# A change to a kernel

A Trainium2 kernel in raw Bass. Each change is traced through the code before it is run; then its result is given, and at the end why.

## The inputs

From the reference program:

~~~python
kernel_name = 'mk_perceiver_d1_seqx_r2_c8b27d'
~~~

The reference program's inputs, by name, type and shape:

~~~text
x: float32 [1, 512, 512]
ctx_1024: float32 [1, 8192, 512]
fside_BxSxS2_0: float32 [1, 512, 8192]
L0_xattn_Wq: float32 [512, 512]
L0_xattn_bq: float32 [512]
L0_xattn_Wk: float32 [512, 512]
L0_xattn_bk: float32 [512]
L0_xattn_Wv: float32 [512, 512]
L0_xattn_bv: float32 [512]
L0_xattn_beta_risk: float32 []
L0_xattn_beta_prio: float32 []
L0_xattn_beta_impl: float32 []
L0_attn_W_qkv: float32 [1536, 512]
L0_attn_b_qkv: float32 [1536]
L0_ffn_gate_w: float32 [8, 512]
L0_ffn_experts_gate_up: float32 [8, 1408, 512]
L0_ffn_experts_down: float32 [8, 512, 704]
L0_ffn_shared_gate_w: float32 [1408, 512]
L0_ffn_shared_up_w: float32 [1408, 512]
L0_ffn_shared_down_w: float32 [512, 1408]
L0_ffn_shared_expert_gate_w: float32 [1, 512]
~~~

## The kernel

This version passes the check below. Parts that the changes do not touch are left out, as marked.

~~~python
from contextlib import ExitStack
import concourse.bass as bass
from concourse import mybir
F32 = mybir.dt.float32
F32R = mybir.dt.float32r
ALU = mybir.AluOpType
ACT = mybir.ActivationFunctionType
AX_X = mybir.AxisListType.X
P = 128
D = 512
S = 512
T = 8192
KC = D // P
ST = S // P
CT = T // P
U = 4
E = 8
NI = 704
SH = 11
ET = 6
HALF = NI - (ET - 1) * P
CAP = 256
MORE = 3
NU = E + MORE
# ... lines 25 to 27 left out
SCALE = float(D) ** -0.5
NEG = -1.0e30
HL = 3
# ... lines 31 to 37 left out
def perceiver_layer(nc, x_in, stream1, ctx_in, wq_in, wk_in, wv_in, wqkv_in, gate_in, shared_in, full_in,
                    half_up_in, half_down_in,
                    cols_in, bv_in, bqkv_in, betas_in, out):
    with ExitStack() as scope:
        KB = 1024
        base = 16512
        def at(name, shape, dt, kb):
            return nc.alloc_sbuf_tensor_at(name, shape, dt, offset=base + int(kb * KB))
        def sem(name):
            return scope.enter_context(nc.semaphore(name))
        x = at("x", [P, ST, D], F32, 0)
        ident = at("ident", [P, P], F32, 8)
        ones = at("ones", [P, P], F32, 8.5)
        causal = at("causal", [P, P], F32, 9)
        lower = at("lower", [P, E * E], F32, 9.5)
        gate = at("gate", [P, KC, E + 1], F32, 9.75)
        cols = at("cols", [P, 20], F32, 10)
# ... lines 55 to 59 left out
        mcol = at("mcol", [P, ST], F32, 10.40625)
        nbias = at("nbias", [P, ST], F32, 10.4375)
# ... lines 62 to 71 left out
        qk_hi = at("qk_hi", [P, KC, S], F32R, 12)
        qk_lo = at("qk_lo", [P, KC, S], F32R, 20)
        runmax = at("runmax", [P, S], F32, 28)
        shift = at("shift", [P, S], F32, 30)
        ring1 = at("ring1", [P, U, 2, D], F32, 32)
        ring2 = at("ring2", [P, R2, 2, D], F32, 48)
        c_hi = at("c_hi", [P, 2, D], F32R, 68)
# ... lines 79 to 85 left out
        att = at("att", [P, CT, S], F32, 76)
        qb = at("qb", [P, S], F32, 204)
        wq_hi = at("wq_hi", [P, KC, D], F32R, 76)
        wq_lo = at("wq_lo", [P, KC, D], F32R, 84)
        wk_hi = at("wk_hi", [P, KC, D], F32R, 92)
        wk_lo = at("wk_lo", [P, KC, D], F32R, 100)
        wq = at("wq", [P, KC, D], F32, 116)
        wk = at("wk", [P, KC, D], F32, 124)
# ... lines 94 to 106 stand in the diff
        late = at("late", [P, LATE, D], F32, 76)
        late_h = at("late_h", [P, LATE, D], F32R, 108)
        late_l = at("late_l", [P, LATE, D], F32R, 140)
        ln = at("ln", [P, ST, D], F32, 174)
        lnT_hi = at("lnT_hi", [P, KC, S], F32R, 182)
        lnT_lo = at("lnT_lo", [P, KC, S], F32R, 64)
        cT_hi = at("cT_hi", [P, KC, S], F32R, 190)
        cT_lo = at("cT_lo", [P, KC, S], F32R, 56)
# ... lines 115 to 141 left out
        before = at("before", [P, P], F32, 202.5)
# ... lines 143 to 148 left out
        more = at("more", [P, 1], mybir.dt.int32, 66.125)
        which = at("which", [P, MORE], mybir.dt.int32, 66.1875)
        over = at("over", [P, E], F32, 66.25)
        over_rank = at("over_rank", [P, E], F32, 66.375)
        over_hot = at("over_hot", [P, MORE, E], F32, 66.5)
        which32 = at("which32", [P, MORE], F32, 66.625)
        slot_row = at("slot_row", [P, CAP], F32, 67)
        gate_diag = at("gate_diag", [P, ST, P], F32, 68)
# ... lines 157 to 163 stand in the diff
        ring2_full = [sem(f"ring2_full{s}") for s in range(R2)]
        raw_full = [sem(f"raw_full{s}") for s in range(RAW)]
        pool_step, dve_step = sem("pool_step"), sem("dve_step")
        consts_ready = sem("consts_ready")
        var_ready, std_ready, ln_ready = sem("var_ready"), sem("std_ready"), sem("ln_ready")
        lnT_psum, lnT_ready = sem("lnT_psum"), sem("lnT_ready")
        wqhi_ready, wqlo_ready, wkhi_ready, wklo_ready = sem("wqhi_ready"), sem("wqlo_ready"), sem("wkhi_ready"), sem("wklo_ready")
# ... lines 171 to 177 stand in the diff
        shifted, exp_done, p_hi_ready, p_lo_ready, summed = sem("shifted"), sem("exp_done"), sem("p_hi_ready"), sem("p_lo_ready"), sem("summed")
        hi2_ready, lo2_ready, pv_done = sem("hi2_ready"), sem("lo2_ready"), sem("pv_done")
        sum_psum, cT_even, cT_odd, o_psum = sem("sum_psum"), sem("cT_even"), sem("cT_odd"), sem("o_psum")
        sum_read = sem("sum_read")
        qkv_psum, qk2_ready, v_ready = sem("qkv_psum"), sem("qk2_ready"), sem("v_ready")
        sc_psum, nbias_ready, probs_ready, pT_psum, pT_ready, y_psum = sem("sc_psum"), sem("nbias_ready"), sem("probs_ready"), sem("pT_psum"), sem("pT_ready"), sem("y_psum")
        split3_ready, logit_psum, logit_ready, gexp_ready = sem("split3_ready"), sem("logit_psum"), sem("logit_ready"), sem("gexp_ready")
        taken_ready, place_psum, gate_ready, turned_psum, turned_ready = sem("taken_ready"), sem("place_psum"), sem("gate_ready"), sem("turned_psum"), sem("turned_ready")
        iota_ready, more_ready, wb_psum, wb_ready = sem("iota_ready"), sem("more_ready"), sem("wb_psum"), sem("wb_ready")
        t_hi_ready, t_lo_ready, pick_ready = sem("t_hi_ready"), sem("t_lo_ready"), sem("pick_ready")
        gather_hi_psum, gather_lo_psum, xg_hi_ready, xg_lo_ready = sem("gather_hi_psum"), sem("gather_lo_psum"), sem("xg_hi_ready"), sem("xg_lo_ready")
        place_b_psum, back_ready, own_ready = sem("place_b_psum"), sem("back_ready"), sem("own_ready")
        y_hi_ready, y_lo_ready, scatter_psum, added = sem("y_hi_ready"), sem("y_lo_ready"), sem("scatter_psum"), sem("added")
        down_hi_ready, down_lo_ready = sem("down_hi_ready"), sem("down_lo_ready")
        whi_ready, wlo_ready, g_psum, u_psum = sem("whi_ready"), sem("wlo_ready"), sem("g_psum"), sem("u_psum")
        silu_done, prod_done, hhi_ready, h_ready, down_done = sem("silu_done"), sem("prod_done"), sem("hhi_ready"), sem("h_ready"), sem("down_done")
        def first_tile(e):
            return e * ET + SH
        block = scope.enter_context(nc.Block())
        @block.sync
# ... lines 198 to 205 stand in the diff
                for s in range(U):
                    sp.wait_ge(att_ready, g * U + (s - U + 1 + SB))
                    sp.dma_start(ring1[:, s, :, :], stream1[g * U + s]).then_inc(ring1_full[s], 16)
            for s in range(R2):
                sp.dma_start(ring2[:, s, :, :], ctx_in[s]).then_inc(ring2_full[s], 16)
            def refill2(first, last):
                with sp.Fori(first, last) as g:
                    for s in range(R2):
                        sp.wait_ge(lo2_ready, g * R2 + (s - R2 + 1))
                        sp.dma_start(ring2[:, s, :, :], ctx_in[g * R2 + s]).then_inc(ring2_full[s], 16)
            refill2(1, 4)
            sp.wait_ge(exp_done, 6)
            sp.dma_start(late[:, 0:3 * KC, :], wqkv_in.rearrange("p k (j c) -> p (k j) c", c=D)).then_inc(wqkv_loaded, 16)
            sp.wait_ge(exp_done, 8)
            sp.dma_start(late[:, 3 * KC:LATE, :], wv_in).then_inc(wv_loaded, 16)
            refill2(4, CT // 2 // R2)
            sp.wait_ge(late_lo, LATE)
            sp.wait_ge(sum_psum, 1)
            for n in range(SH):
                if n >= RAW:
                    sp.wait_ge(down_lo_ready, n - RAW + 1)
                sp.dma_start(raw[:, n % RAW, :, :], shared_in[n]).then_inc(raw_full[n % RAW], 16)
            def unit(e, expert_):
                for j in range(ET):
                    slot = (SH + j) % RAW
                    sp.wait_ge(down_lo_ready, e * ET + (SH + j - RAW + 1))
                    if j < ET - 1:
                        sp.dma_start(raw[:, slot, :, :], full_in[expert_ * (ET - 1) + j]).then_inc(raw_full[slot], 16)
                    else:
                        sp.dma_start(raw[:, slot, 0, :], half_up_in[expert_]).then_inc(raw_full[slot], 16)
                        sp.dma_start(raw[0:HALF, slot, 1, :], half_down_in[expert_]).then_inc(raw_full[slot], 16)
            with sp.Fori(0, E) as e:
                unit(e, e)
            sp.wait_ge(more_ready, 1)
            extra = sp.value_load(more[0:1, 0:1], min_val=0, max_val=MORE)
            for m in range(MORE):
                with sp.If(extra > m):
                    unit(E + m, sp.value_load(which[0:1, m:m + 1], min_val=0, max_val=E - 1))
            for st in range(ST):
                sp.wait_ge(added, extra * ST + (E * ST + st + 1))
                sp.dma_start(out[st * P:(st + 1) * P, :], x[:, st, :]).then_inc(out_stored, 16)
            sp.wait_ge(out_stored, 16 * ST)
        @block.gpsimd
        def _(pool):
            steps = [0]
            def step(ins):
                steps[0] += 1
                ins.then_inc(pool_step, 1)
                pool.wait_ge(pool_step, steps[0])
            step(pool.memset(ident[:, :], 0.0))
            step(pool.affine_select(out=ident[:, :], in_=ident[:, :], compare_op=ALU.not_equal, fill=1.0,
                                    base=0, pattern=[[-1, P]], channel_multiplier=1))
            step(pool.memset(ones[:, :], 1.0))
            step(pool.memset(causal[:, :], 0.0))
            step(pool.affine_select(out=causal[:, :], in_=causal[:, :], compare_op=ALU.is_ge, fill=NEG,
                                    base=0, pattern=[[-1, P]], channel_multiplier=1))
            step(pool.memset(lower[:, :], 1.0))
# ... lines 263 to 273 stand in the diff
                    pool.tensor_tensor(c_lo[:, s % 2, :], ring1[:, s, 0, :], c_hi[:, s % 2, :].bitcast(F32),
                                       ALU.subtract).then_inc(lo1_ready, 1)
            def low_parts(n, slot, w_slot_):
                pool.wait_ge(whi_ready, n + 1)
                pool.tensor_tensor(w_lo[:, w_slot_, 0:2, :], raw[:, slot, 0:2, :], w_hi[:, w_slot_, 0:2, :].bitcast(F32),
                                   ALU.subtract).then_inc(wlo_ready, 1)
                pool.wait_ge(down_hi_ready, n + 1)
                pool.tensor_tensor(w_lo[:, w_slot_, 2, :], raw[:, slot, 2, :], w_hi[:, w_slot_, 2, :].bitcast(F32),
                                   ALU.subtract).then_inc(down_lo_ready, 1)
# ... lines 283 to 292 left out
            with pool.Fori(0, pool.value_load(more[0:1, 0:1], min_val=0, max_val=MORE) + E) as e:
                for j in range(ET - 1):
                    low_parts(e * ET + (SH + j), (SH + j) % RAW, (SH + j) % HL)
                slot, w = (SH + ET - 1) % RAW, (SH + ET - 1) % HL
                pool.wait_ge(whi_ready, e * ET + (SH + ET))
                pool.tensor_tensor(w_lo[:, w, 0, :], raw[:, slot, 0, :], w_hi[:, w, 0, :].bitcast(F32),
                                   ALU.subtract).then_inc(wlo_ready, 1)
                pool.wait_ge(down_hi_ready, e * ET + (SH + ET))
                pool.tensor_tensor(w_lo[0:HALF, w, 1, :], raw[0:HALF, slot, 1, :],
# ... lines 302 to 311 stand in the diff
            def evacuate_lnT(n, i, st, to, bank):
                cut = slice(st * P, (st + 1) * P)
# ... lines 314 to 339 stand in the diff
                act.activation(p32[:, s % 2, :, :], att[:, bass.ds((g * R2 + s) * 2, 2), :],
                               ACT.Exp).then_inc(exp_done, 1)
                act.wait_ge(pv_done, g * R2 + (s + 1))
                act.wait_ge(ring2_full[s], g * 16 + 16)
                act.activation(d_hi[:, s % 2, :, :], ring2[:, s, :, :], ACT.Copy).then_inc(hi2_ready, 1)
                act.wait_ge(exp_done, g * R2 + (s + 1))
                act.activation(p_hi[:, s % 2, :, :], p32[:, s % 2, :, :], ACT.Copy).then_inc(p_hi_ready, 1)
            with act.Fori(0, LATE_FROM // R2) as g:
# ... lines 348 to 351 left out
            with act.Fori(LATE_FROM // R2, CT // 2 // R2) as g:
                for s in range(R2):
                    pair(g, s)
                    c = g * R2 + (s - LATE_FROM)
                    act.activation(late_h[:, c, :], late[:, c, :], ACT.Copy).then_inc(late_hi, 1)
            act.wait_ge(pv_done, CT // 2 + 2)
            act.dma_start(bqkv_b[:, :], bqkv_in.to_broadcast([P, D])).then_inc(bqkv_loaded, 16)
            for k in range(0, KC, 2):
                act.activation(cT_hi[:, k, :], ps[:, 4 + k, :], ACT.Copy).then_inc(cT_even, 1)
            root(2, 0, 0)
            root(2, 1, 1)
            root(2, 2, 2)
            evacuate_lnT(2, 0, 0, lnT_hi, 4)
            root(2, 3, 3)
            for st in range(1, ST):
                evacuate_lnT(2, st, st, lnT_hi, 4)
            for j in range(2 * KC):
                act.wait_ge(qkv_psum, ST + j + 1)
                to = (qT if j < KC else kT)[:, j % KC, :]
                act.activation(to, ps[:, (4 + j) % 8, :], ACT.Identity, bias=cols[:, 8 + j:9 + j]).then_inc(qk2_ready, 1)
            def exponentials(n, i):
                w = (i + 1) * P
                act.wait_ge(nbias_ready, n + 1)
                act.activation(probs[:, i, 0:w], ps[:, 4 + i, 0:w], ACT.Exp, bias=nbias[:, i:i + 1], scale=SCALE,
                               accum_out=rowsum[:, i:i + 1]).then_inc(probs_ready, 1)
            def evacuate_pT(n, i):
                w = (i + 1) * P
                act.wait_ge(pT_psum, n + 1)
                act.activation(pT[:, i, 0:w], ps[:, i, 0:w], ACT.Copy).then_inc(pT_ready, 1)
# ... lines 381 to 385 left out
            def high_parts(n, k, fill, half=False):
# ... lines 387 to 389 left out
                if half:
                    act.activation(w_hi[:, w, 0, :], raw[:, slot, 0, :], ACT.Copy).then_inc(whi_ready, 1)
                    act.activation(w_hi[0:HALF, w, 1, :], raw[0:HALF, slot, 1, :], ACT.Copy).then_inc(down_hi_ready, 1)
                else:
                    act.activation(w_hi[:, w, 0:2, :], raw[:, slot, 0:2, :], ACT.Copy).then_inc(whi_ready, 1)
                    act.activation(w_hi[:, w, 2, :], raw[:, slot, 2, :], ACT.Copy).then_inc(down_hi_ready, 1)
# ... lines 396 to 403 left out
            def silu(n, k, width, half=False):
# ... lines 405 to 407 left out
                if half:
                    act.activation(up_half[:, :], ps[HALF:2 * HALF, p, 0:width], ACT.Copy)
# ... lines 410 to 412 left out
            def gathered(e, banks):
                act.wait_ge(gather_hi_psum, e + 1)
                act.activation(xg_hi[:, :, :].rearrange("p k c -> p (k c)"),
                               ps[:, banks:banks + 2, :].rearrange("p a b -> p (a b)"), ACT.Copy).then_inc(xg_hi_ready, 1)
            def output(e):
                act.wait_ge(down_done, e * ET + (SH + ET + CREDIT))
                act.activation(y_hi[:, :, :], ps[:, 2:4, :], ACT.Copy).then_inc(y_hi_ready, 1)
# ... lines 420 to 430 left out
            for n, st in enumerate(DOWN):
                root(3, n, st)
# ... lines 433 to 439 left out
            act.activation(ex[:, :, E], lg[:, :, E], ACT.Exp, scale=-1.0).then_inc(gexp_ready, 1)
            act.activation(t_hi[:, :, :], ln[:, :, :], ACT.Copy).then_inc(t_hi_ready, 1)
            for n in range(SH):
                silu(n, n, S)
                if n == 0:
                    act.wait_ge(wb_psum, 1)
                    act.activation(wb[:, :], ps[:, 7, :], ACT.Copy).then_inc(wb_ready, 1)
# ... lines 447 to 454 left out
            with act.Fori(1, final) as e:
# ... lines 456 to 458 left out
        def _(pe):
            pe.sem_inc(s_psum, 2)
            pe.sem_inc(pv_done, 2)
            pe.sem_inc(down_done, CREDIT)
            def turn_ln(n, i, st, src, bank):
                pe.wait_ge(ln_ready, (n - 1) * ST + i + 1)
                for k in range(KC):
                    mm = pe.transpose(ps[:, bank + st, k * P:(k + 1) * P], src[:, st, k * P:(k + 1) * P],
                                      ident[:, :])
                mm.then_inc(lnT_psum, 1)
            def product(bank, width, lhs, rhs, terms):
                for k in range(terms):
                    mm = pe.matmul(ps[:, bank, 0:width], lhs(k), rhs(k), start=(k == 0), stop=(k == terms - 1))
                return mm
            def split_product(bank, width, lhs, rhs, terms, term_ready=None):
                for k in range(terms):
                    if term_ready is not None:
                        pe.wait_ge(term_ready, k + 1)
                    (lh, ll), (rh, rl) = lhs(k), rhs(k)
                    pe.matmul(ps[:, bank, 0:width], lh, rh, start=(k == 0), stop=False)
                    pe.matmul(ps[:, bank, 0:width], lh, rl, start=False, stop=False)
                    mm = pe.matmul(ps[:, bank, 0:width], ll, rh, start=False, stop=(k == terms - 1))
                return mm
            def both(hi, lo, k, a, b):
                return hi[:, k, a:b], lo[:, k, a:b]
            def open_sums():
                for b in range(4, 8):
                    for q in range(4):
                        pe.matmul(ps[:, b, q * P:(q + 1) * P], zero16[:, :], zero16[:, :], start=(q == 0), stop=False,
                                  skip_group_check=True)
            pe.wait_ge(consts_ready, 1)
            for st in range(ST):
# ... lines 491 to 515 stand in the diff
                    for k in range(KC):
# ... lines 517 to 522 stand in the diff
            mm.then_inc(maxT_psum, 1)
            pe.wait_ge(diag_ready, 1)
# ... lines 525 to 530 stand in the diff
                    m = g * R2 + (s + 1)
                    slot = s % 2
                    def add(a, b):
                        for t in range(2):
                            for d in range(KC):
                                mm = pe.matmul(ps[:, 4 + d, :], a[:, slot, t, d * P:(d + 1) * P], b[:, slot, t, :],
                                               start=False, stop=False, skip_group_check=True)
                        return mm
                    pe.wait_ge(hi2_ready, m)
                    pe.wait_ge(p_hi_ready, m)
                    add(d_hi, p_hi)
                    pe.wait_ge(lo2_ready, m)
                    add(d_lo, p_hi)
                    pe.wait_ge(p_lo_ready, m)
                    add(d_hi, p_lo).then_inc(pv_done, 1)
            pe.wait_ge(summed, CT // 2 + 2)
            for st in range(ST):
                for t in range(2):
                    mm = pe.matmul(ps[:, 3, st:st + 1], expsum[:, t, st * P:(st + 1) * P], ones[:, 0:1],
                                   start=(t == 0), stop=(t == 1))
            mm.then_inc(sum_psum, 1)
# ... lines 552 to 559 left out
            def out_low(st):
                pe.wait_ge(cT_lo_ready, KC)
                for k in range(KC):
                    mm = pe.matmul(ps[:, st, :], cT_lo[:, k, st * P:(st + 1) * P], late_h[:, 3 * KC + k, :],
                                   start=False, stop=(k == KC - 1))
                mm.then_inc(o_psum, 1)
# ... lines 566 to 572 left out
            def value(st):
                pe.wait_ge(lnT_ready, ST + st + 1)
                pe.wait_ge(lnT_lo_ready, ST + st + 1)
                split_product(st, D, lambda k: both(lnT_hi, lnT_lo, k, st * P, (st + 1) * P),
                              lambda k: both(late_h, late_l, 3 * k + 2, 0, D), KC).then_inc(qkv_psum, 1)
# ... lines 578 to 582 left out
            for j in range(2 * KC):
                if j >= KC:
                    pe.wait_ge(v_ready, j - KC + 1)
                split_product((4 + j) % 8, S,
                              lambda k: both(late_h, late_l, 3 * k + j // KC, j % KC * P, (j % KC + 1) * P),
                              lambda k: both(lnT_hi, lnT_lo, k, 0, S), KC).then_inc(qkv_psum, 1)
# ... lines 589 to 592 left out
            def turn_probs(n, i):
                pe.wait_ge(probs_ready, n + 1)
                for k in range(i + 1):
                    mm = pe.transpose(ps[:, i, k * P:(k + 1) * P], probs[:, i, k * P:(k + 1) * P], ident[:, :])
                mm.then_inc(pT_psum, 1)
# ... lines 598 to 607 left out
            for n, st in enumerate(DOWN):
                pe.wait_ge(lnT_ready, 2 * ST + n + 1)
                for k in range(KC):
                    mm = pe.matmul(ps[:, 4, 16 * st:16 * st + E + 1], ln3T[:, k, st * P:(st + 1) * P], gate[:, k, :],
                                   start=(k == 0), stop=(k == KC - 1))
            mm.then_inc(logit_psum, 1)
# ... lines 614 to 617 left out
            def up_shared(n):
                wait_split(n)
                for part, bank, done in ((0, n % 2, g_psum), (1, 2 + n % 2, u_psum)):
                    split_product(bank, S, lambda k: tuple(w[:, n % HL, part, k * P:(k + 1) * P] for w in (w_hi, w_lo)),
                                  lambda k: both(l_hi, l_lo, k, 0, S), KC).then_inc(done, 1)
            def down_shared(n):
# ... lines 624 to 626 left out
                for st in range(ST):
                    hi, lo = (h[:, n % 2, st * P:(st + 1) * P] for h in (h_hi, h_lo))
                    for a, b in ((hi, w_hi), (hi, w_lo), (lo, w_hi)):
                        mm = pe.matmul(ps[:, 4 + st, :], a, b[:, n % HL, 2, :], start=False, stop=(n == SH - 1),
                                       skip_group_check=True)
                mm.then_inc(down_done, 1)
            def up(e, j):
                k = SH + j
                wait_split(e * ET + k)
                for part in range(1 if j == ET - 1 else 2):
                    out_ = ps[:, k % 2, part * CAP:(part + 1) * CAP]
                    for c in range(KC):
# ... lines 639 to 641 left out
                        mm = pe.matmul(out_, lo, xg_hi[:, c, :], start=False, stop=(c == KC - 1))
                mm.then_inc(g_psum, 1)
            def down(e, j):
# ... lines 645 to 650 left out
                for s in range(2):
                    hi, lo = (h[0:rows_, k % 2, s * P:(s + 1) * P] for h in (h_hi, h_lo))
                    for t, (a, b) in enumerate(((hi, w_hi), (hi, w_lo), (lo, w_hi))):
                        mm = pe.matmul(ps[:, 2 + s, :], a, b[0:rows_, k % HL, part, :], start=(j == 0 and t == 0),
                                       stop=(j == ET - 1 and t == 2))
                mm.then_inc(down_done, 1)
            def gather(e, banks):
                for part, bank, done in ((t_hi, banks, gather_hi_psum), (t_lo, banks + 2, gather_lo_psum)):
                    for k in range(KC):
                        for st in range(ST):
                            mm = pe.matmul(ps[:, bank + k // 2, (k % 2) * CAP:(k % 2 + 1) * CAP],
# ... lines 662 to 664 left out
                    mm.then_inc(done, 1)
# ... lines 666 to 669 left out
            def scatter(e, first_st, last_st):
# ... lines 671 to 673 left out
                for st in range(first_st, last_st):
                    for s in range(2):
                        for part in (y_hi, y_lo):
                            mm = pe.matmul(ps[:, 4 + st, :], back[:, s, st * P:(st + 1) * P], part[:, s, :],
                                           start=(s == 0 and part is y_hi), stop=(s == 1 and part is y_lo))
                    mm.then_inc(scatter_psum, 1)
            def turn_places():
                pe.wait_ge(added, ST)
                for st in range(ST):
                    mm = pe.matmul(ps[0:NU, 4, st * P:(st + 1) * P], place[:, st, :], ident[:, :],
                                   start=True, stop=True)
                mm.then_inc(turned_psum, 1)
# ... lines 686 to 714 left out
            for st in range(ST):
                for q in range(st + 1):
                    pe.matmul(ps[:, 5, st * E:(st + 1) * E], before[:, :] if q == st else ones[:, :], taken[:, q, :],
                              start=(q == 0), stop=(q == st))
            for q in range(ST):
                mm = pe.matmul(ps[:, 5, ST * E:(ST + 1) * E], ones[:, :], taken[:, q, :],
                               start=(q == 0), stop=(q == ST - 1))
            mm.then_inc(place_psum, 1)
            pe.wait_ge(gate_ready, 1)
            pe.matmul(ps[:, 7, :], ones[:, :], gate_diag[:, :, :].rearrange("p t c -> p (t c)"), start=True,
# ... lines 725 to 738 left out
            with pe.Fori(1, final) as e:
# ... lines 740 to 742 left out
        def _(dve):
            steps = [0]
            def step(ins):
                steps[0] += 1
                ins.then_inc(dve_step, 1)
                dve.wait_ge(dve_step, steps[0])
            def moments(st):
                step(dve.bn_stats(stats[:, st, :], x[:, st, :]))
                step(dve.bn_aggr(mv[:, st, :], stats[:, st, :]))
                dve.tensor_scalar(mv[:, st, 1:2], mv[:, st, 1:2], EPS, None, ALU.add).then_inc(var_ready, 1)
            def normalize(n, i, st, to):
                dve.wait_ge(std_ready, (n - 1) * ST + i + 1)
                step(dve.reciprocal(rstd[:, st:st + 1], std[:, st:st + 1]))
                dve.tensor_scalar(to[:, st, :], x[:, st, :], mv[:, st, 0:1], rstd[:, st:st + 1],
                                  ALU.subtract, ALU.mult).then_inc(ln_ready, 1)
# ... lines 758 to 760 left out
            def low_lnT(n, i, st, hi, lo, bank):
                cut = slice(st * P, (st + 1) * P)
                dve.wait_ge(lnT_ready, (n - 1) * ST + i + 1)
                turned = ps[:, bank + st, :].rearrange("p (k c) -> p k c", k=KC)
                dve.tensor_tensor(lo[:, :, cut], turned, hi[:, :, cut].bitcast(F32),
                                  ALU.subtract).then_inc(lnT_lo_ready, 1)
            for st in range(ST):
                dve.wait_ge(x_loaded[st], 16)
                moments(st)
# ... lines 770 to 808 stand in the diff
                    dve.scalar_tensor_tensor(out=att[:, g * U + s, :], in0=ring1[:, s, 1, :], scalar=beta[:, 0:1],
                                             in1=ps[:, s, :], op0=ALU.mult, op1=ALU.add).then_inc(att_ready, 1)
                    dve.wait_ge(att_ready, g * U + (s + 1 + SB))
                    dve.wait_ge(max_done, g * U + (s + 1))
                    dve.tensor_tensor(runmax[:, :], runmax[:, :], att[:, g * U + s, :], ALU.max).then_inc(max_done, 1)
            dve.wait_ge(maxT_psum, 1)
            step(dve.tensor_reduce(mcol[:, :], ps[:, 0, :].rearrange("p (q c) -> p q c", q=ST), AX_X, ALU.max))
            for q in range(ST):
# ... lines 817 to 822 stand in the diff
            def shift_pair(rows):
                dve.tensor_tensor(rows, rows, shift[:, :].unsqueeze(1).to_broadcast([P, 2, S]),
                                  ALU.add).then_inc(shifted, 1)
            for m in range(AHEAD):
                shift_pair(att[:, 2 * m:2 * m + 2, :])
            step(dve.memset(expsum[:, :, :], 0.0))
            def lows(g, s):
                m = g * R2 + (s + 1)
                slot = s % 2
                dve.wait_ge(hi2_ready, m)
                dve.tensor_tensor(d_lo[:, slot, :, :], ring2[:, s, :, :], d_hi[:, slot, :, :].bitcast(F32),
                                  ALU.subtract).then_inc(lo2_ready, 1)
                dve.wait_ge(p_hi_ready, m)
                dve.tensor_tensor(p_lo[:, slot, :, :], p32[:, slot, :, :], p_hi[:, slot, :, :].bitcast(F32),
                                  ALU.subtract).then_inc(p_lo_ready, 1)
                dve.wait_ge(summed, g * R2 + (s + 2))
                dve.tensor_tensor(expsum[:, :, :], expsum[:, :, :], p32[:, slot, :, :], ALU.add).then_inc(summed, 1)
            def late_low(g, s):
                c = g * R2 + (s - LATE_FROM)
                dve.wait_ge(late_hi, g * R2 + (s + 1 - LATE_FROM))
                dve.tensor_tensor(late_l[:, c, :], late[:, c, :], late_h[:, c, :].bitcast(F32),
                                  ALU.subtract).then_inc(late_lo, 1)
            with dve.Fori(0, LATE_FROM // R2) as g:
# ... lines 846 to 848 left out
            with dve.Fori(LATE_FROM // R2, CT // 2 // R2 - 1) as g:
# ... lines 850 to 853 left out
            g = CT // 2 // R2 - 1
# ... lines 855 to 860 left out
            dve.wait_ge(pv_done, CT // 2 + 2)
# ... lines 862 to 865 left out
            for k in range(KC):
                dve.tensor_tensor(cT_lo[:, k, :], ps[:, 4 + k, :], cT_hi[:, k, :].bitcast(F32),
                                  ALU.subtract).then_inc(cT_lo_ready, 1)
# ... lines 869 to 871 left out
            for st in range(ST):
                dve.wait_ge(o_psum, st + 1)
                step(dve.scalar_tensor_tensor(out=x[:, st, :], in0=ps[:, st, :], scalar=rinv[:, st:st + 1],
                                              in1=x[:, st, :], op0=ALU.mult, op1=ALU.add))
# ... lines 876 to 884 left out
            for st in range(ST):
                dve.wait_ge(qkv_psum, st + 1)
                dve.tensor_tensor(v[:, st, :], ps[:, st, :], bqkv_b[:, :], ALU.add).then_inc(v_ready, 1)
            for n, i in enumerate(DOWN):
                w = (i + 1) * P
                dve.wait_ge(sc_psum, n + 1)
                step(dve.tensor_tensor(ps[:, 4 + i, i * P:w], ps[:, 4 + i, i * P:w], causal[:, :], ALU.add))
                step(dve.tensor_reduce(mcol[:, i:i + 1], ps[:, 4 + i, 0:w], AX_X, ALU.max))
                dve.tensor_scalar(nbias[:, i:i + 1], mcol[:, i:i + 1], -SCALE, None, ALU.mult).then_inc(nbias_ready, 1)
            for n, i in enumerate(DOWN):
# ... lines 895 to 897 left out
                step(dve.scalar_tensor_tensor(out=x[:, i, :], in0=ps[:, 4 + i, :], scalar=rinv[:, i:i + 1],
                                              in1=x[:, i, :], op0=ALU.mult, op1=ALU.add))
# ... lines 900 to 903 left out
            for n, st in enumerate(DOWN):
                cut = slice(st * P, (st + 1) * P)
                dve.wait_ge(lnT_ready, 2 * ST + n + 1)
                step(dve.tensor_copy(l_hi[:, :, cut], ln3T[:, :, cut]))
                dve.tensor_tensor(l_lo[:, :, cut], ln3T[:, :, cut], l_hi[:, :, cut].bitcast(F32),
                                  ALU.subtract).then_inc(split3_ready, 1)
# ... lines 910 to 912 left out
            step(dve.tensor_reduce(mcol[:, :], le, AX_X, ALU.max))
            step(dve.tensor_tensor(le, le, mcol[:, :].unsqueeze(2).to_broadcast([P, ST, E]), ALU.subtract))
            dve.sem_inc(logit_ready, 1)
            other = le.unsqueeze(2).to_broadcast([P, ST, E, E])
            own = le.unsqueeze(3).to_broadcast([P, ST, E, E])
# ... lines 918 to 921 left out
            step(dve.tensor_tensor(cmp_ge[:, :, :], cmp_ge[:, :, :],
                                   lower[:, :].unsqueeze(1).to_broadcast([P, ST, E * E]), ALU.mult))
            step(dve.tensor_tensor(cmp_gt[:, :, :], cmp_gt[:, :, :], cmp_ge[:, :, :], ALU.max))
            step(dve.tensor_reduce(rank[:, :, :], gt, AX_X, ALU.add))
# ... lines 926 to 929 left out
            step(dve.tensor_reduce(rowsum[:, :], ex[:, :, 0:E], AX_X, ALU.add))
            step(dve.reciprocal(rinv[:, :], rowsum[:, :]))
            step(dve.tensor_scalar(ex[:, :, E], ex[:, :, E], 1.0, None, ALU.add))
            step(dve.reciprocal(gate_col[:, :], ex[:, :, E]))
            dve.tensor_tensor(gate_diag[:, :, :], ident[:, :].unsqueeze(1).to_broadcast([P, ST, P]),
                              gate_col[:, :].unsqueeze(2).to_broadcast([P, ST, P]), ALU.mult).then_inc(gate_ready, 1)
# ... lines 936 to 938 left out
            step(dve.tensor_reduce(most[:, :], over[:, :], AX_X, ALU.add))
# ... lines 940 to 942 left out
            step(dve.tensor_tensor(earlier, low, over[:, :].unsqueeze(1).to_broadcast([P, E, E]), ALU.mult))
            step(dve.tensor_reduce(over_rank[:, :], earlier, AX_X, ALU.add))
            for m in range(MORE):
                ins = dve.scalar_tensor_tensor(out=over_hot[:, m, :], in0=over_rank[:, :], scalar=float(m),
                                               in1=over[:, :], op0=ALU.is_equal, op1=ALU.mult)
            step(ins)
            step(dve.tensor_tensor(scratch[:, 0, :, :], over_hot[:, :, :],
                                   slot_row[:, 0:E].unsqueeze(1).to_broadcast([P, MORE, E]), ALU.mult))
            step(dve.tensor_reduce(which32[:, :], scratch[:, 0, :, :], AX_X, ALU.add))
            step(dve.tensor_copy(which[:, :], which32[:, :]))
            step(dve.scalar_tensor_tensor(out=place[:, :, 0:E], in0=ps[:, 5, 0:ST * E].rearrange("p (t e) -> p t e", e=E),
                                          scalar=FAR, in1=taken[:, :, :], op0=ALU.subtract, op1=ALU.mult))
            step(dve.tensor_scalar(place[:, :, 0:E], place[:, :, 0:E], FAR, None, ALU.add))
            dve.sem_inc(more_ready, 1)
            step(dve.tensor_tensor(wn[:, :, 0:E], ex[:, :, 0:E], rinv[:, :].unsqueeze(2).to_broadcast([P, ST, E]),
                                   ALU.mult))
            for table in (place, wn):
                step(dve.tensor_tensor(scratch[:, :, :, :], table[:, :, 0:E].unsqueeze(2).to_broadcast([P, ST, MORE, E]),
# ... lines 961 to 967 left out
            def hidden(n, k, up_rows_, width, rows_, weight=None):
# ... lines 969 to 974 left out
                dve.tensor_tensor(h, gated[0:rows_, p, 0:width], up_rows_, ALU.mult).then_inc(prod_done, 1)
# ... lines 976 to 981 left out
                dve.tensor_tensor(h_lo[0:rows_, p, 0:width], h, h_hi[0:rows_, p, 0:width].bitcast(F32),
                                  ALU.subtract).then_inc(h_ready, 1)
            for n in range(SH):
# ... lines 985 to 987 left out
                if n == 0:
                    dve.wait_ge(t_hi_ready, 1)
                    dve.tensor_tensor(t_lo[:, :, :], ln[:, :, :], t_hi[:, :, :].bitcast(F32),
                                      ALU.subtract).then_inc(t_lo_ready, 1)
# ... lines 992 to 1001 left out
            def own_row(e):
                dve.tensor_tensor(own_places[0:NU, :], places_t[0:NU, :],
                                  ident[0:NU, bass.ds(e, 1)].to_broadcast([NU, S]), ALU.mult).then_inc(own_ready, 1)
            def way_back(e):
                dve.wait_ge(place_b_psum, e + 1)
                for s in range(2):
                    ins = dve.tensor_scalar(back[:, s, :], ps[:, 4, :], slot_col[:, s:s + 1], None, ALU.is_equal)
                ins.then_inc(back_ready, 1)
            def low_output(e):
                dve.wait_ge(y_hi_ready, e + 1)
                dve.tensor_tensor(y_lo[:, :, :], ps[:, 2:4, :], y_hi[:, :, :].bitcast(F32),
                                  ALU.subtract).then_inc(y_lo_ready, 1)
# ... lines 1014 to 1103 left out
~~~

## The check

Each version is built for the chip and then run in the instruction-level simulator with its race detector on. The run must end, and the outputs must be finite and agree with the reference within bounds. A version can fail by a data race, a semaphore race, a deadlock, NaN or inf, wrong values, a read of memory that it has not written, or a refusal by the build. The simulator fills memory that was never written with NaN and refuses most reads of bytes that still belong to an earlier tile.

## Change 1, to the kernel above

~~~diff
--- before.py
+++ after.py
@@ -94,13 +94,8 @@
         ln_a = at("ln_a", [P, ST, D], F32, 132)
         lna_hi = at("lna_hi", [P, KC, S], F32R, 140)
         lna_lo = at("lna_lo", [P, KC, S], F32R, 148)
-        q32 = at("q32", [P, KC, S], F32, 156)
         q_hi = at("q_hi", [P, KC, S], F32R, 164)
         q_lo = at("q_lo", [P, KC, S], F32R, 172)
-        qk32 = at("qk32", [P, KC, S], F32, 180)
-        bkb = at("bkb", [P, KC, P], F32, 188)
-        bkb_hi = at("bkb_hi", [P, KC, P], F32R, 190)
-        bkb_lo = at("bkb_lo", [P, KC, P], F32R, 192)
         bv_b = at("bv_b", [P, D], F32, 194)
         shift_t = at("shift_t", [P, S], F32, 32)
         diag = at("diag", [P, ST, P], F32, 34)
@@ -157,7 +152,9 @@
         scratch = at("scratch", [P, ST, MORE, E], F32, 70)
         gate_col = at("gate_col", [P, ST], F32, 71)
         ps = scope.enter_context(nc.psum_tensor("ps", [P, 8, 512], F32))
-        wq_loaded, wk_loaded, small_loaded = sem("wq_loaded"), sem("wk_loaded"), sem("small_loaded")
+        small_loaded = sem("small_loaded")
+        wk_loaded = [sem(f"wk_loaded{h}") for h in range(2)]
+        wq_loaded = [sem(f"wq_loaded{k}") for k in range(KC)]
         wv_loaded, wqkv_loaded, bqkv_loaded, out_stored = sem("wv_loaded"), sem("wqkv_loaded"), sem("bqkv_loaded"), sem("out_stored")
         x_loaded = [sem(f"x_loaded{st}") for st in range(ST)]
         ring1_full = [sem(f"ring1_full{s}") for s in range(U)]
@@ -171,7 +168,8 @@
         lnT_lo_ready, q_psum, q_ready, qlo_ready = sem("lnT_lo_ready"), sem("q_psum"), sem("q_ready"), sem("qlo_ready")
         qk_psum, qk_ready = sem("qk_psum"), sem("qk_ready")
         late_hi, late_lo, cT_lo_ready = sem("late_hi"), sem("late_lo"), sem("cT_lo_ready")
-        bkb_ready, qb_psum = sem("bkb_ready"), sem("qb_psum")
+        qb_terms, qb_psum, qb_ready = sem("qb_terms"), sem("qb_psum"), sem("qb_ready")
+        qkhi_ready, late_small = sem("qkhi_ready"), sem("late_small")
         hi1_ready, lo1_ready, s_psum = sem("hi1_ready"), sem("lo1_ready"), sem("s_psum")
         att_ready, max_done = sem("att_ready"), sem("max_done")
         maxT_psum, diag_ready, maxb_psum, shift_ready = sem("maxT_psum"), sem("diag_ready"), sem("maxb_psum"), sem("shift_ready")
@@ -198,8 +196,10 @@
         def _(sp):
             for st in range(ST):
                 sp.dma_start(x[:, st, :], x_in[st * P:(st + 1) * P, :]).then_inc(x_loaded[st], 16)
-            sp.dma_start(wq[:, :, :], wq_in).then_inc(wq_loaded, 16)
-            sp.dma_start(wk[:, :, :], wk_in).then_inc(wk_loaded, 16)
+            for k in range(0, KC, 2):
+                sp.dma_start(wk[:, k:k + 2, :], wk_in[:, k:k + 2, :]).then_inc(wk_loaded[k // 2], 16)
+            sp.dma_start(bv_b[:, :], bv_in.to_broadcast([P, D])).then_inc(late_small, 16)
+            sp.dma_start(gate[:, :, :], gate_in).then_inc(late_small, 16)
             for s in range(U):
                 sp.dma_start(ring1[:, s, :, :], stream1[s]).then_inc(ring1_full[s], 16)
             with sp.Fori(1, CT // U) as g:
@@ -263,11 +263,14 @@
             low = lower[:, :].rearrange("p (e j) -> p e j", j=E)
             pool.affine_select(out=low, in_=low, compare_op=ALU.is_gt, fill=0.0,
                                base=0, pattern=[[1, E], [-1, E]], channel_multiplier=0).then_inc(consts_ready, 1)
-            pool.wait_ge(wqhi_ready, 1)
-            pool.tensor_tensor(wq_lo[:, 2:4, :], wq[:, 2:4, :], wq_hi[:, 2:4, :].bitcast(F32),
-                               ALU.subtract).then_inc(wqlo_ready, 1)
-            pool.wait_ge(wkhi_ready, 1)
-            pool.tensor_tensor(wk_lo[:, :, :], wk[:, :, :], wk_hi[:, :, :].bitcast(F32), ALU.subtract).then_inc(wklo_ready, 1)
+            for k in range(KC):
+                pool.wait_ge(wqhi_ready, k + 1)
+                pool.tensor_tensor(wq_lo[:, k, :], wq[:, k, :], wq_hi[:, k, :].bitcast(F32),
+                                   ALU.subtract).then_inc(wqlo_ready, 1)
+            for k in range(0, KC, 2):
+                pool.wait_ge(wkhi_ready, k // 2 + 1)
+                pool.tensor_tensor(wk_lo[:, k:k + 2, :], wk[:, k:k + 2, :], wk_hi[:, k:k + 2, :].bitcast(F32),
+                                   ALU.subtract).then_inc(wklo_ready, 1)
             with pool.Fori(0, CT // U) as g:
                 for s in range(U):
                     pool.wait_ge(hi1_ready, g * U + (s + 1))
@@ -302,10 +305,10 @@
                                    w_hi[0:HALF, w, 1, :].bitcast(F32), ALU.subtract).then_inc(down_lo_ready, 1)
         @block.scalar
         def _(act):
+            for k in range(KC):
+                act.dma_start(wq[:, k, :], wq_in[:, k, :]).then_inc(wq_loaded[k], 16)
             act.dma_start(cols[:, 0:16], cols_in).then_inc(small_loaded, 16)
             act.dma_start(betas[:, :], betas_in.to_broadcast([P, 3])).then_inc(small_loaded, 16)
-            act.dma_start(gate[:, :, :], gate_in).then_inc(small_loaded, 16)
-            act.dma_start(bv_b[:, :], bv_in.to_broadcast([P, D])).then_inc(small_loaded, 16)
             def root(n, i, st):
                 act.wait_ge(var_ready, (n - 1) * ST + i + 1)
                 act.activation(std[:, st:st + 1], mv[:, st, 1:2], ACT.Sqrt).then_inc(std_ready, 1)
@@ -314,26 +317,45 @@
                 act.wait_ge(lnT_psum, (n - 1) * ST + i + 1)
                 turned = ps[:, bank + st, :].rearrange("p (k c) -> p k c", k=KC)
                 act.activation(to[:, :, cut], turned, ACT.Copy).then_inc(lnT_ready, 1)
-            for st in range(ST):
-                root(1, st, st)
-            act.wait_ge(wq_loaded, 16)
-            act.activation(wq_hi[:, :, :], wq[:, :, :], ACT.Copy).then_inc(wqhi_ready, 1)
+            def wq_high(k):
+                act.wait_ge(wq_loaded[k], 16)
+                act.activation(wq_hi[:, k, :], wq[:, k, :], ACT.Copy).then_inc(wqhi_ready, 1)
+            root(1, 0, 0)
+            root(1, 1, 1)
+            wq_high(0)
+            root(1, 2, 2)
             evacuate_lnT(1, 0, 0, lna_hi, 4)
+            root(1, 3, 3)
             evacuate_lnT(1, 1, 1, lna_hi, 4)
-            act.wait_ge(wk_loaded, 16)
-            act.activation(wk_hi[:, :, :], wk[:, :, :], ACT.Copy).then_inc(wkhi_ready, 1)
+            wq_high(1)
             evacuate_lnT(1, 2, 2, lna_hi, 4)
             evacuate_lnT(1, 3, 3, lna_hi, 4)
-            act.wait_ge(small_loaded, 64)
+            wq_high(2)
+            wq_high(3)
+            for k in range(0, KC, 2):
+                act.wait_ge(wk_loaded[k // 2], 16)
+                act.activation(wk_hi[:, k:k + 2, :], wk[:, k:k + 2, :], ACT.Copy).then_inc(wkhi_ready, 1)
+            def ctx_high(g, s):
+                act.wait_ge(s_psum, g * U + (s + 1))
+                act.wait_ge(ring1_full[s], g * 16 + 16)
+                act.activation(c_hi[:, s % 2, :], ring1[:, s, 0, :], ACT.Copy).then_inc(hi1_ready, 1)
+            act.wait_ge(small_loaded, 32)
             for e in range(KC):
                 act.wait_ge(q_psum, e + 1)
-                act.activation(q32[:, e, :], ps[:, e, :], ACT.Identity, bias=cols[:, e:e + 1]).then_inc(q_ready, 1)
-            with act.Fori(0, CT // U) as g:
+                act.activation(q_hi[:, e, :], ps[:, e, :], ACT.Identity, bias=cols[:, e:e + 1]).then_inc(q_ready, 1)
+            ctx_high(0, 0)
+            ctx_high(0, 1)
+            for d in range(KC):
+                act.wait_ge(qk_psum, d + 1)
+                act.activation(qk_hi[:, d, :], ps[:, 4 + d, :], ACT.Copy, scale=SCALE).then_inc(qkhi_ready, 1)
+            ctx_high(0, 2)
+            ctx_high(0, 3)
+            with act.Fori(1, CT // U) as g:
                 for s in range(U):
-                    act.wait_ge(s_psum, g * U + (s + 1))
-                    act.wait_ge(ring1_full[s], g * 16 + 16)
-                    act.activation(c_hi[:, s % 2, :], ring1[:, s, 0, :], ACT.Copy).then_inc(hi1_ready, 1)
+                    ctx_high(g, s)
             act.wait_ge(s_psum, CT + 2)
+            act.wait_ge(qb_psum, 1)
+            act.activation(qb[:, :], ps[:, 4, :], ACT.Copy, scale=SCALE).then_inc(qb_ready, 1)
             def pair(g, s):
                 act.wait_ge(summed, g * R2 + (s + 1))
                 act.wait_ge(shifted, g * R2 + (s + 1))
@@ -491,25 +513,29 @@
                 turn_ln(1, st, st, ln_a, 4)
             pe.wait_ge(lnT_ready, ST)
             pe.wait_ge(lnT_lo_ready, ST)
-            pe.wait_ge(wqlo_ready, 2)
-            for e in range(KC):
-                split_product(e, S, lambda k: both(wq_hi, wq_lo, k, e * P, (e + 1) * P),
-                              lambda k: both(lna_hi, lna_lo, k, 0, S), KC).then_inc(q_psum, 1)
-            pe.wait_ge(wklo_ready, 1)
+            for k in range(KC):
+                pe.wait_ge(wqlo_ready, k + 1)
+                for e in range(KC):
+                    cut = slice(e * P, (e + 1) * P)
+                    pe.matmul(ps[:, e, :], wq_hi[:, k, cut], lna_hi[:, k, :], start=(k == 0), stop=False)
+                    pe.matmul(ps[:, e, :], wq_hi[:, k, cut], lna_lo[:, k, :], start=False, stop=False)
+                    mm = pe.matmul(ps[:, e, :], wq_lo[:, k, cut], lna_hi[:, k, :], start=False, stop=(k == KC - 1))
+                    if k == KC - 1:
+                        mm.then_inc(q_psum, 1)
+            pe.wait_ge(wklo_ready, 2)
             for d in range(KC):
                 split_product(4 + d, S, lambda k: both(wk_hi, wk_lo, k, d * P, (d + 1) * P),
                               lambda k: both(q_hi, q_lo, k, 0, S), KC,
                               term_ready=qlo_ready).then_inc(qk_psum, 1)
-            pe.wait_ge(bkb_ready, 1)
-            split_product(3, S, lambda k: both(bkb_hi, bkb_lo, k, 0, P),
-                          lambda k: both(q_hi, q_lo, k, 0, S), KC).then_inc(qb_psum, 1)
-            pe.wait_ge(qk_ready, KC + 1)
+            pe.wait_ge(qb_terms, 1)
             with pe.Fori(0, CT // U) as g:
                 for s in range(U):
                     pe.wait_ge(hi1_ready, g * U + (s + 1))
                     pe.wait_ge(att_ready, g * U + (s + 1))
                     for k in range(KC):
                         hi = c_hi[:, s % 2, k * P:(k + 1) * P]
+                        if s == 0:
+                            pe.wait_ge(qk_ready, k + 1)
                         pe.matmul(ps[:, s, :], hi, qk_hi[:, k, :], start=(k == 0), stop=False)
                         pe.matmul(ps[:, s, :], hi, qk_lo[:, k, :], start=False, stop=False)
                     pe.wait_ge(lo1_ready, g * U + (s + 1))
@@ -517,6 +543,7 @@
                         mm = pe.matmul(ps[:, s, :], c_lo[:, s % 2, k * P:(k + 1) * P], qk_hi[:, k, :],
                                        start=False, stop=(k == KC - 1))
                     mm.then_inc(s_psum, 1)
+            pe.matmul(ps[:, 4, :], ones[:, :], qb[:, :], start=True, stop=True).then_inc(qb_psum, 1)
             pe.wait_ge(max_done, CT + 1)
             for q in range(ST):
                 mm = pe.transpose(ps[:, 0, q * P:(q + 1) * P], runmax[:, q * P:(q + 1) * P], ident[:, :])
@@ -525,6 +552,7 @@
             for q in range(ST):
                 mm = pe.matmul(ps[:, 1, q * P:(q + 1) * P], ones[:, :], diag[:, q, :], start=True, stop=True)
             mm.then_inc(maxb_psum, 1)
+            pe.wait_ge(qb_ready, 1)
             open_sums()
             with pe.Fori(0, CT // 2 // R2) as g:
                 for s in range(R2):
@@ -770,39 +798,37 @@
                 if st >= 1:
                     normalize(1, st - 1, st - 1, ln_a)
             normalize(1, ST - 1, ST - 1, ln_a)
-            dve.wait_ge(wqhi_ready, 1)
-            dve.tensor_tensor(wq_lo[:, 0:2, :], wq[:, 0:2, :], wq_hi[:, 0:2, :].bitcast(F32),
-                              ALU.subtract).then_inc(wqlo_ready, 1)
             for st in range(ST):
                 low_lnT(1, st, st, lna_hi, lna_lo, 4)
-            dve.wait_ge(consts_ready, 1)
-            dve.wait_ge(small_loaded, 64)
-            for k in range(KC):
-                ins = dve.tensor_scalar(bkb[:, k, :], ones[:, :], cols[:, 4 + k:5 + k], None, ALU.mult)
-            step(ins)
-            step(dve.tensor_copy(bkb_hi[:, :, :], bkb[:, :, :]))
-            dve.tensor_tensor(bkb_lo[:, :, :], bkb[:, :, :], bkb_hi[:, :, :].bitcast(F32), ALU.subtract).then_inc(bkb_ready, 1)
-            dve.wait_ge(ln_ready, ST)
-            for st in range(ST):
-                ins = dve.tensor_tensor(x[:, st, :], x[:, st, :], bv_b[:, :], ALU.add)
-            step(ins)
+            dve.wait_ge(small_loaded, 32)
+            step(dve.tensor_tensor(mcol[:, :], cols[:, 0:4], cols[:, 4:8], ALU.mult))
+            step(dve.tensor_reduce(nbias[:, 0:1], mcol[:, :], AX_X, ALU.add))
             step(dve.tensor_tensor(beta[:, :], betas[:, 0:1], betas[:, 1:2], ALU.add))
             step(dve.tensor_tensor(beta[:, :], beta[:, :], betas[:, 2:3], ALU.subtract))
             dve.memset(zero16[:, :], 0.0)
             dve.memset(runmax[:, :], -3.0e38).then_inc(max_done, 1)
             for e in range(KC):
                 dve.wait_ge(q_ready, e + 1)
-                step(dve.tensor_copy(q_hi[:, e, :], q32[:, e, :]))
-                dve.tensor_tensor(q_lo[:, e, :], q32[:, e, :], q_hi[:, e, :].bitcast(F32),
-                                  ALU.subtract).then_inc(qlo_ready, 1)
+                dve.scalar_tensor_tensor(out=q_lo[:, e, :], in0=ps[:, e, :], scalar=cols[:, e:e + 1],
+                                         in1=q_hi[:, e, :].bitcast(F32), op0=ALU.add,
+                                         op1=ALU.subtract).then_inc(qlo_ready, 1)
+            step(dve.tensor_scalar(qb[:, :], ps[:, 0, :], cols[:, 4:5], nbias[:, 0:1], ALU.mult, ALU.add))
+            for e in range(1, KC):
+                ins = dve.scalar_tensor_tensor(out=qb[:, :], in0=ps[:, e, :], scalar=cols[:, 4 + e:5 + e], in1=qb[:, :],
+                                               op0=ALU.mult, op1=ALU.add)
+                if e < KC - 1:
+                    step(ins)
+            ins.then_inc(qb_terms, 1)
             for d in range(KC):
-                dve.wait_ge(qk_psum, d + 1)
-                step(dve.tensor_scalar(qk32[:, d, :], ps[:, 4 + d, :], SCALE, None, ALU.mult))
-                step(dve.tensor_copy(qk_hi[:, d, :], qk32[:, d, :]))
-                dve.tensor_tensor(qk_lo[:, d, :], qk32[:, d, :], qk_hi[:, d, :].bitcast(F32),
-                                  ALU.subtract).then_inc(qk_ready, 1)
-            dve.wait_ge(qb_psum, 1)
-            dve.tensor_scalar(qb[:, :], ps[:, 3, :], SCALE, None, ALU.mult).then_inc(qk_ready, 1)
+                dve.wait_ge(qkhi_ready, d + 1)
+                dve.scalar_tensor_tensor(out=qk_lo[:, d, :], in0=ps[:, 4 + d, :], scalar=SCALE,
+                                         in1=qk_hi[:, d, :].bitcast(F32), op0=ALU.mult,
+                                         op1=ALU.subtract).then_inc(qk_ready, 1)
+            dve.wait_ge(ln_ready, ST)
+            dve.wait_ge(late_small, 32)
+            for st in range(ST):
+                ins = dve.tensor_tensor(x[:, st, :], x[:, st, :], bv_b[:, :], ALU.add)
+            step(ins)
             with dve.Fori(0, CT // U) as g:
                 for s in range(U):
                     dve.wait_ge(s_psum, g * U + (s + 1 + 2))
@@ -817,6 +843,7 @@
                 ins = dve.tensor_scalar(diag[:, q, :], ident[:, :], mcol[:, q:q + 1], None, ALU.mult)
             ins.then_inc(diag_ready, 1)
             dve.wait_ge(maxb_psum, 1)
+            dve.wait_ge(qb_ready, 1)
             step(dve.tensor_tensor(shift_t[:, :], ps[:, 1, :], qb[:, :], ALU.add))
             dve.tensor_tensor(shift[:, :], qb[:, :], shift_t[:, :], ALU.subtract).then_inc(shift_ready, 1)
             dve.wait_ge(shift_ready, 1)
~~~

### Trace

1. Hunks in order.
- Allocations: q32, qk32, bkb, bkb_hi, bkb_lo go.
- Semaphores: wk_loaded becomes 2, wq_loaded becomes 4. New are qb_terms, qb_ready, qkhi_ready, late_small; bkb_ready goes.
- SP: wk in two pieces, bv_b and gate move here on late_small.
- Pool: wq_lo in four pieces, wk_lo in two.
- ACT: wq DMAs; roots, evacuations and high parts interleaved; q_hi written from banks 0-3, qk_hi from banks 4-7; four peeled ctx_high calls; qb rewritten from bank 4.
- PE: q product ordered k outside e; qk_ready waits inside the loop; qb matmul into bank 4; a qb_ready wait before open_sums.
- DVE: mcol/nbias dot product, q_lo, qb terms, qk_lo, x += bv_b later, and a qb_ready wait.

2. Loads. small_loaded now gets two DMAs (cols, betas), total 32, and both ACT and DVE wait 32. That is the full total, so no partial completion can satisfy it. late_small gets bv_b and gate, total 32, and DVE waits 32 before reading bv_b. Gate is read by PE at the logits. DVE passes `wait_ge(late_small, 32)` before its main-loop att_ready and max_done increments, and PE waits `max_done, CT + 1`, so gate has landed by then. Each wq piece has its own semaphore, and so does each half of wk.

3. Can the interleaved start lock? DVE runs moments 0, moments 1, normalize 0, moments 2, normalize 1, moments 3, normalize 2, normalize 3. ACT runs root 0, root 1 (var_ready 2), wq_high(0) on a DMA alone, then root 2 (var_ready 3). Moments 2 needs normalize 0, which needs std_ready 1, given by root 0. Evacuate 0 needs ln_ready 1 and the PE transpose. Root 3 needs moments 3 behind normalize 1, with std_ready 2 already present. Evacuate 1 to 3 follow normalize 1 to 3, whose std_ready 2, 3, 4 precede them on ACT. No cycle.

4. Weight low parts. ACT raises wqhi_ready to 4 and Pool waits 1 to 4. The removed DVE half of wq_lo is covered, since Pool writes k = 0..3 in full. PE waits `wqlo_ready, k + 1`; Pool alone increments it. wklo_ready reaches 2 and PE waits 2.

5. The q product. For k=0 each bank 0..3 gets start=True; at k=3 the last matmul in bank e has stop=True and raises q_psum to e+1. The four open groups lie in four separate banks, so first_mm of one clears no other group's bits (the Trainium skill's PSUM page puts the clearing at one bank by quadrant). ACT reads bank e after q_psum e+1 while PE is in bank e+1 or later. DVE reads bank e only after q_ready e+1, so ACT and DVE never share a bank.

6. Are q_hi and q_lo right? q_hi = round(ps + bq) and q_lo = (ps + cols[:, e]) - q_hi, the same sum as the old q32. There is one PSUM tensor input, one SBUF tensor input and one SBUF pointer scalar, all from partition 0. Legal for VectorE.

7. The qb arithmetic. Old: SCALE * sum over e and partitions of bk * (ps + bq). New: mcol = bq*bk over 4 columns, nbias[:,0] their sum, qb = ps0*bk0 + nbias, then bk1..bk3 terms. The all-ones matmul sums over partitions, and ACT scales by SCALE. Equal. Ordering: mcol and nbias are stepped; qb at e=0,1,2 is stepped; e=3 raises qb_terms. mcol spans 16 bytes at 10.40625 KB, ending at 10.421875, and nbias begins at 10.4375: no overlap.

8. Banks 0-3 before the main loop. PE's first main write to bank 0 could meet a DVE read for qb. `pe.wait_ge(qb_terms, 1)` stands before the loop, and the last increment follows the stepped reads of banks 0-2 and its own read of bank 3. ACT's reads precede q_ready, hence precede it too. Ordered.

9. qk_hi and qk_lo. The qk groups go to banks 4-7; the earlier lnT contents were released by lnT_ready ST and lnT_lo_ready ST. ACT copies with scale after qk_psum d+1; DVE reads after qkhi_ready d+1, computing ps*SCALE - qk_hi. Same value as qk32 - qk_hi. ACTIVATE applies scale before its function, and the Trainium skill's ScalarE page allows an immediate one.

10. Peeled ctx_high. s_psum starts at 2, so (0,0) waits 1 and (0,1) waits 2: both pass and fill c_hi slots 0 and 1. ACT then writes four qk_hi. (0,2) waits s_psum 3, which needs PE's s=0, which needs qk_ready 4, from DVE after qkhi_ready 4, already emitted. It also needs lo1_ready 1, from Pool after hi1_ready 1. No cycle. The Fori then runs g=1..15; at g=15, s=3 it waits s_psum 64 and ring1_full[3] 256, the old numbers.

11. In-loop waits. At s=0, k=0..3 waits qk_ready 1..4; DVE now gives exactly 4 where the old count was 5. Later trips find 4. At s=1..3 PE is already behind the s=0 waits. After the loop s_psum is 66 = CT+2, matching ACT's wait.

12. Overlay of att. att[0] sits at 76 over wq_hi, later chunks over wk, ln_a, lna, q_hi and q_lo, and chunk 59 over bv_b at 194. The first att write follows s_psum 3, hence all qk products, hence the Pool and ACT readers of the weights. DVE reads bv_b and steps before the loop. The moved x adds still follow `ln_ready, ST`, so normalize has finished reading x.

13. qb through bank 4. The last earlier readers of bank 4 are ACT (qkhi_ready) and DVE (qk_ready 1, waited by PE). PE writes bank 4 and raises qb_psum; ACT waits it, so PE's read of qb is finished before ACT overwrites it. PE writes bank 4 again only in open_sums, behind `pe.wait_ge(qb_ready, 1)`. DVE waits qb_ready before shift_t. Meanwhile the transposes and diag matmuls use banks 0 and 1. qb at 204 KB lies just past att's end (76 + 128).

14. Removed DVE wait on consts_ready. DVE's diag reads ident. PE waited consts_ready before the transposes, and DVE later waits lnT_ready and s_psum, so the order holds by chain. The five removed buffers are named in no printed line outside the hunks; left-out lines cannot be checked. The semaphore count grows by 7, and the printed names stay below the 256 on the core, of which some are reserved.

15. Weighing: no fault found. The riskiest new access is bank 4 with qb: PE write, ACT read, PE reuse. It is closed by `pe.wait_ge(qb_ready, 1)` before open_sums. Next is banks 0-3, closed by `pe.wait_ge(qb_terms, 1)`. The forecast is that the run ends with the reference's values.

Verdict before the run: it passes the check (chance of passing: 90 in 100).

### Result

The version passed the check. It also gave the right result on a Trainium2 chip.

## Why change 1 passed

A near version failed with a semaphore race:

~~~text
SemaphoreRace: Activation (I-814) waits for semaphore $100 wk_loaded >= 16, which can be met by SP (I-162) (incremented it to 16) and also by SP (I-163) (incremented it to 32): on hardware the wait may pass after either.
~~~

From that version to this one:

~~~diff
--- before.py
+++ after.py
@@ -153,5 +153,6 @@
         gate_col = at("gate_col", [P, ST], F32, 71)
         ps = scope.enter_context(nc.psum_tensor("ps", [P, 8, 512], F32))
-        wk_loaded, small_loaded = sem("wk_loaded"), sem("small_loaded")
+        small_loaded = sem("small_loaded")
+        wk_loaded = [sem(f"wk_loaded{h}") for h in range(2)]
         wq_loaded = [sem(f"wq_loaded{k}") for k in range(KC)]
         wv_loaded, wqkv_loaded, bqkv_loaded, out_stored = sem("wv_loaded"), sem("wqkv_loaded"), sem("bqkv_loaded"), sem("out_stored")
@@ -197,5 +198,5 @@
                 sp.dma_start(x[:, st, :], x_in[st * P:(st + 1) * P, :]).then_inc(x_loaded[st], 16)
             for k in range(0, KC, 2):
-                sp.dma_start(wk[:, k:k + 2, :], wk_in[:, k:k + 2, :]).then_inc(wk_loaded, 16)
+                sp.dma_start(wk[:, k:k + 2, :], wk_in[:, k:k + 2, :]).then_inc(wk_loaded[k // 2], 16)
             sp.dma_start(bv_b[:, :], bv_in.to_broadcast([P, D])).then_inc(late_small, 16)
             sp.dma_start(gate[:, :, :], gate_in).then_inc(late_small, 16)
@@ -333,5 +334,5 @@
             wq_high(3)
             for k in range(0, KC, 2):
-                act.wait_ge(wk_loaded, 8 * k + 16)
+                act.wait_ge(wk_loaded[k // 2], 16)
                 act.activation(wk_hi[:, k:k + 2, :], wk[:, k:k + 2, :], ACT.Copy).then_inc(wkhi_ready, 1)
             def ctx_high(g, s):
~~~

The easiest place to break is the split load of `wk`. SP starts two DMAs back to back with nothing between them, and ACT wants the first half before the second. This version gives each half its own semaphore: `.then_inc(wk_loaded[k // 2], 16)`, met by `act.wait_ge(wk_loaded[k // 2], 16)`, so 16 can only mean that this half has landed.

The near version put both on one `wk_loaded` and waited `8 * k + 16`, that is 16 and then 32. The wait for 32 is the full total and safe. The wait for 16 is not. The message says it can be met by SP I-162, which brings the count to 16, and also by I-163. The message adds that on hardware the wait may pass after either, and the Trainium skill's DMA page gives the reason: DMAs in flight finish in no fixed order, and their engine increments mix in a shared count. ACT could then round `wk[:, 0:2, :]` before it had arrived.

The other new counts hold. `small_loaded` and `late_small` are each awaited only at their full 32, and every `wq` piece has its own semaphore. Banks 0-3 are released by `pe.wait_ge(qb_terms, 1)` and bank 4 by `pe.wait_ge(qb_ready, 1)`.

The trace in hindsight. Step 2 decided it: it held that a full total of 32 cannot be met by a partial completion, and that each `wq` piece and each half of `wk` has its own semaphore. It gave the shared-count danger only briefly, and step 15 ranked bank 4 above it.



Recounted: 10 semaphores come and 3 go, a growth of 7; chunk 59 of `att` starts at 76 + 118 = 194; the last peeled-loop trip waits 64 and 256; `s_psum` ends at 66.

Step 14 left one doubt on left-out lines, whether a removed buffer is still named there; the build and run settle that none is. The clean run also agrees with the orders in steps 3, 8, 10 and 13.

To carry over. When one load is split into several DMAs so that a consumer can start on the first piece, check that each piece has its own semaphore, or that every wait on a shared one leaves uncounted only increments that are ordered after that wait or after the increments it counts.
